# A change to a kernel

A Trainium2 kernel in Tile for eight cores. Each change is traced through the code before it is run; then its result is given, and at the end why.

## The inputs

From the reference program:

~~~python
kernel_name = 'mk_xattn_seq_d2_seqx_r4_41b850'
~~~

The reference program's inputs, by name, type and shape, before any split over the cores:

~~~text
x: bfloat16 [8, 512, 256]
ctx_1024: bfloat16 [8, 1024, 256]
L0_xattn_W_qkv: bfloat16 [768, 256]
L0_xattn_b_qkv: bfloat16 [768]
L0_xattn_W_o: bfloat16 [256, 256]
L0_xattn_b_o: bfloat16 [256]
L0_xattn_ln_gamma: bfloat16 [256]
L0_xattn_ln_beta: bfloat16 [256]
L1_xattn_Wq: bfloat16 [256, 256]
L1_xattn_bq: bfloat16 [256]
L1_xattn_Wk: bfloat16 [256, 256]
L1_xattn_bk: bfloat16 [256]
L1_xattn_Wv: bfloat16 [256, 256]
L1_xattn_bv: bfloat16 [256]
L1_xattn_Wo: bfloat16 [256, 256]
L1_xattn_bo: bfloat16 [256]
L1_xattn_ln_gamma: bfloat16 [256]
L1_xattn_ln_beta: bfloat16 [256]
~~~

## The kernel

This version passes the check below. Lines that stand in the diff are not repeated here, as marked.

~~~python
import concourse.bass as bass
# ... lines 2 to 336 stand in the diff
~~~

## The check

Each version is built for the chip and then run in the instruction-level simulator with its race detector on. The run must end, and the outputs must be finite and agree with the reference within bounds. A version can fail by a data race, a semaphore race, a deadlock, NaN or inf, wrong values, a read of memory that it has not written, or a refusal by the build. The simulator fills memory that was never written with NaN and refuses most reads of bytes that still belong to an earlier tile. Tile gives a tile its slot at its first write; tiles of one tag take their slots in the order in which the code first writes them, while other ready work may be reordered; a deadlock over slots is found when the kernel is built.

## Change 1, to the kernel above

~~~diff
--- before.py
+++ after.py
@@ -2,335 +2,407 @@
 from concourse import mybir
 BF = mybir.dt.bfloat16
 F32 = mybir.dt.float32
+I32 = mybir.dt.int32
 ALU = mybir.AluOpType
 ACTF = mybir.ActivationFunctionType
 AX = mybir.AxisListType
+ET = mybir.EngineType
 ALL8 = ("core_a", "core_b", "hbm")
 GROUPS = [list(range(8))]
+TWO_ONES = 1.003662109375
 def input_shard_spec():
     return {"x": (ALL8, None, None), "ctx_1024": (ALL8, None, None)}
 def kernel(tc, ins, outs):
+    from contextlib import ExitStack
+    import struct
     nc = tc.nc
     P = 128
-    NQT, NKT = 4, 8
-    QB = 256
-    from contextlib import ExitStack
+    NQT, NKT, QB = 4, 8, 256
+    two_ones = struct.unpack("<f", struct.pack("<I", 0x3F803F80))[0]
+    V, A, G, T, S = nc.vector, nc.scalar, nc.gpsimd, nc.tensor, nc.sync
     with ExitStack() as es:
         const = es.enter_context(tc.tile_pool(name="const", bufs=1))
         work = es.enter_context(tc.tile_pool(name="work", bufs=2))
         pp = es.enter_context(tc.tile_pool(name="pp", bufs=6))
         psS = es.enter_context(tc.tile_pool(name="psS", bufs=2, space=bass.MemoryType.PSUM))
-        psA = es.enter_context(tc.tile_pool(name="psA", bufs=2, space=bass.MemoryType.PSUM))
         psM = es.enter_context(tc.tile_pool(name="psM", bufs=2, space=bass.MemoryType.PSUM))
-        V, A, G, T, S = nc.vector, nc.scalar, nc.gpsimd, nc.tensor, nc.sync
+        es.enter_context(tc.manual_schedule(engines={ET.PE, ET.Activation, ET.DVE, ET.SP}))
+        ct = lambda shape, dt, name: const.tile(shape, dt, name=name)
+        wt = lambda shape, dt, name: work.tile(shape, dt, name=name, tag=name)
+        wqkv = [ct([P, 2, 256], BF, f"wqkv{i}") for i in range(3)]
+        wsrc = ins["L0_xattn_W_qkv"][:, :].rearrange("(t p) c -> p t c", p=P)
+        ctx = [ct([P, 4, 256], BF, f"ctx{i}") for i in range(2)]
+        csrc = ins["ctx_1024"][0, :, :].rearrange("(p t) c -> p t c", p=P)
+        xs = [ct([P, 2, 256], BF, f"xs{i}") for i in range(2)]
+        xsrc = ins["x"][0, :, :].rearrange("(p t) c -> p t c", p=P)
+        S.dma_start(out=ctx[0][:], in_=csrc[:, 0:4, :])
+        A.dma_start(out=wqkv[1][:], in_=wsrc[:, 2:4, :])
+        S.dma_start(out=xs[0][:], in_=xsrc[:, 0:2, :])
+        A.dma_start(out=wqkv[0][:], in_=wsrc[:, 0:2, :])
+        S.dma_start(out=ctx[1][:], in_=csrc[:, 4:8, :])
+        A.dma_start(out=wqkv[2][:], in_=wsrc[:, 4:6, :])
         A.preload_act_table_set("natural_log_exp_and_others")
-        wqkv = const.tile([P, 6, 256], BF, name="wqkv")
-        wsrc = ins["L0_xattn_W_qkv"][:, :].rearrange("(t p) c -> p t c", p=P)
-        ctx = const.tile([P, NKT, 256], BF, name="ctx")
-        csrc = ins["ctx_1024"][0, :, :].rearrange("(p t) c -> p t c", p=P)
-        xs = const.tile([P, NQT, 256], BF, name="xs")
-        xsrc = ins["x"][0, :, :].rearrange("(p t) c -> p t c", p=P)
-        S.dma_start(out=ctx[:, 0:4, :], in_=csrc[:, 0:4, :])
-        A.dma_start(out=wqkv[:, 2:4, :], in_=wsrc[:, 2:4, :])
-        S.dma_start(out=ctx[:, 4:8, :], in_=csrc[:, 4:8, :])
-        A.dma_start(out=wqkv[:, 0:2, :], in_=wsrc[:, 0:2, :])
-        S.dma_start(out=xs[:, :, :], in_=xsrc)
-        A.dma_start(out=wqkv[:, 4:6, :], in_=wsrc[:, 4:6, :])
-        ident = const.tile([P, P], BF, name="ident")
+        ident = ct([P, P], BF, "ident")
         G.memset(ident[:], 1.0)
         G.affine_select(out=ident[:], in_=ident[:], compare_op=ALU.is_equal, fill=0.0, base=0,
                         pattern=[[-1, P]], channel_multiplier=1)
-        brow = const.tile([32, P], BF, name="brow")
-        G.memset(brow[:], 0.0)
-        padv = lambda r: brow[r:r + 4, :].rearrange("g (j e) -> g j e", e=32)[:, :, 0:16]
-        hsrc = lambda ap: ap.rearrange("(g j d) -> g j d", j=4, d=16)
+        u32 = lambda ap: ap.bitcast(F32)
+        brow = ct([32, P], BF, "brow")
+        G.memset(u32(brow[:]), 0.0)
         bqkv = ins["L0_xattn_b_qkv"]
-        S.dma_start(out=padv(0), in_=hsrc(bqkv[0:256]))
-        S.dma_start(out=padv(4), in_=hsrc(bqkv[256:512]))
-        A.dma_start(out=padv(8), in_=hsrc(ins["L1_xattn_bq"][:]))
-        A.dma_start(out=padv(12), in_=hsrc(ins["L1_xattn_bk"][:]))
         csplit = lambda ap: ap.rearrange("(c p) -> c p", p=P)
-        S.dma_start(out=brow[16:18, :], in_=csplit(ins["L1_xattn_ln_gamma"][:]))
-        S.dma_start(out=brow[18:20, :], in_=csplit(ins["L1_xattn_ln_beta"][:]))
-        A.dma_start(out=brow[20:22, :], in_=csplit(bqkv[512:768]))
-        A.dma_start(out=brow[22:24, :], in_=csplit(ins["L1_xattn_bv"][:]))
-        wo0 = const.tile([P, 2, 256], BF, name="wo0")
-        S.dma_start(out=wo0[:], in_=ins["L0_xattn_W_o"][:, :].rearrange("(t p) c -> p t c", p=P))
-        w1 = {}
-        for n, eng in (("Wk", S), ("Wv", A), ("Wq", S), ("Wo", A)):
-            w1[n] = const.tile([P, 2, 256], BF, name="w1" + n)
-            eng.dma_start(out=w1[n][:], in_=ins["L1_xattn_" + n][:, :].rearrange("(t p) c -> p t c", p=P))
+        def padded_bias(row, src):
+            d = brow[row:row + 4, :]
+            s = src.rearrange("(a j e d) -> a e j d", a=2, j=4, e=2)
+            for a in range(2):
+                for e in range(2):
+                    r = row + 2 * a + e
+                    G.dma_start(out=brow[r:r + 1, :].rearrange("o (j e d) -> o j e d", e=2, d=16)[:, :, e, :], in_=s[a:a + 1, e, :, :])
+        padded_bias(0, bqkv[0:256])
+        G.dma_start(out=brow[8:10, :], in_=csplit(bqkv[256:512]))
+        wqT = [ct([P, 2, 2, 2, 4, 2, 16], BF, f"wqT{l}") for l in range(2)]
+        G.memset(u32(wqT[0][:].rearrange("p c a e j f d -> p (c a e j f d)")), 0.0)
+        vaug = [[ct([P, 16, 32], BF, f"vaug{l}_{k}") for k in range(NKT)] for l in range(2)]
+        for k in range(NKT):
+            G.memset(u32(vaug[0][k][:])[:, :, 8:16], two_ones)
+        padded_bias(4, ins["L1_xattn_bq"][:])
+        G.dma_start(out=brow[10:12, :], in_=csplit(ins["L1_xattn_bk"][:]))
+        G.dma_start(out=brow[16:18, :], in_=csplit(ins["L1_xattn_ln_gamma"][:]))
+        G.dma_start(out=brow[18:20, :], in_=csplit(ins["L1_xattn_ln_beta"][:]))
+        G.dma_start(out=brow[20:22, :], in_=csplit(bqkv[512:768]))
+        G.dma_start(out=brow[22:24, :], in_=csplit(ins["L1_xattn_bv"][:]))
+        S.dma_start(out=xs[1][:], in_=xsrc[:, 2:4, :])
+        wo = [ct([P, 2, 256], BF, f"wo{l}") for l in range(2)]
+        S.dma_start(out=wo[0][:], in_=ins["L0_xattn_W_o"][:, :].rearrange("(t p) c -> p t c", p=P))
+        w1 = {"Wo": wo[1]}
+        for n in ("Wk", "Wv", "Wq"):
+            w1[n] = ct([P, 2, 256], BF, "w1" + n)
+        for n in ("Wk", "Wv", "Wq", "Wo"):
+            S.dma_start(out=w1[n][:], in_=ins["L1_xattn_" + n][:, :].rearrange("(t p) c -> p t c", p=P))
         bc = {}
-        for n, key, eng in (("g0", "L0_xattn_ln_gamma", S), ("b0", "L0_xattn_ln_beta", A),
-                            ("bo0", "L0_xattn_b_o", S), ("bo1", "L1_xattn_bo", A)):
-            bc[n] = const.tile([P, 256], BF, name="bc_" + n)
-            eng.dma_start(out=bc[n][:], in_=ins[key][:].partition_broadcast(P))
-        eps = const.tile([P, 1], F32, name="eps")
-        V.memset(eps[:], 1e-5)
-        ones = const.tile([P, P], F32, name="ones")
+        for n, key in (("bo0", "L0_xattn_b_o"), ("g0", "L0_xattn_ln_gamma"), ("b0", "L0_xattn_ln_beta"), ("bo1", "L1_xattn_bo")):
+            bc[n] = ct([P, 256], BF, "bc_" + n)
+            S.dma_start(out=bc[n][:], in_=ins[key][:].partition_broadcast(P))
+        ones = ct([P, P], F32, "ones")
         G.memset(ones[:], 1.0)
-        def padded(name):
-            t = const.tile([P, 2, 4, 4, 32], BF, name=name)
-            G.memset(t[:], 0.0)
-            return t
-        wkT0, wqT0 = padded("wkT0"), padded("wqT0")
-        vaug = [const.tile([P, NKT, 16, 32], BF, name=f"vaug{l}") for l in range(2)]
+        G.memset(u32(wqT[1][:].rearrange("p c a e j f d -> p (c a e j f d)")), 0.0)
+        wop = [ct([P, 2, 4, 4, 32], BF, f"wop{l}") for l in range(2)]
         for l in range(2):
-            G.memset(vaug[l][:], 0.0)
-            G.memset(vaug[l][:, :, :, 16:17], 1.0)
-        wkT1, wqT1 = padded("wkT1"), padded("wqT1")
-        biasT = const.tile([P, 32], F32, name="biasT")
-        bps = psM.tile([P, 32], BF, name="bps", tag="m")
-        T.transpose(bps[:], brow[:], ident[0:32, 0:32])
-        V.tensor_copy(biasT[:], bps[:])
-        evac_i = [0]
-        def copy(out, in_, eng=None):
-            (eng or V).tensor_copy(out, in_) if eng is not A else A.copy(out, in_)
-        def transpose_in(src, ntile, name, engs):
-            dst = const.tile([P, 2, ntile * P], BF, name=name)
-            k = 0
-            for h0 in range(0, ntile, 4):
-                for c in range(2):
-                    ps = psS.tile([P, 4 * P], BF, name="tp", tag="s")
-                    for i in range(4):
-                        T.transpose(ps[:, i * P:(i + 1) * P], src[:, h0 + i, c * P:(c + 1) * P], ident[:])
-                    copy(dst[:, c, h0 * P:(h0 + 4) * P], ps[:], engs[k % len(engs)])
-                    k += 1
-            return dst
-        def wT_padded(src, off, dst, eng):
-            for c in range(2):
-                ps = psM.tile([P, 256], BF, name="wtp", tag="m")
+            G.memset(u32(wop[l][:].rearrange("p o g j e -> p (o g j e)")), 0.0)
+        for k in range(NKT):
+            G.memset(u32(vaug[1][k][:])[:, :, 8:16], two_ones)
+        biasT = ct([P, 32], F32, "biasT")
+        def copy(out, in_, eng):
+            A.copy(out, in_) if eng is A else eng.tensor_copy(out, in_)
+        ctxT = [ct([P, 2, 512], BF, f"ctxT{i}") for i in range(2)]
+        xT = [ct([P, 2, QB], BF, f"xT{i}") for i in range(2)]
+        kT = [[ct([P, 1024], BF, f"kT{l}_{a}") for a in range(2)] for l in range(2)]
+        qT = [[[ct([P, QB], BF, f"qT{l}_{b}_{g}") for g in range(4)] for b in range(2)] for l in range(2)]
+        def mtile(n, dt):
+            return psM.tile([P, n], dt, name="mt", tag="m")
+        def stile(n, dt):
+            return psS.tile([P, n], dt, name="st_", tag="s")
+        def t_ctx(i, c, eng, alloc=mtile):
+            ps = alloc(512, BF)
+            for k in range(4):
+                T.transpose(ps[:, k * P:(k + 1) * P], ctx[i][:, k, c * P:(c + 1) * P], ident[:])
+            copy(ctxT[i][:, c, :], ps[:], eng)
+        def t_x(i, eng, alloc=mtile):
+            ps = alloc(512, BF)
+            for c in range(2):
+                for k in range(2):
+                    T.transpose(ps[:, (2 * c + k) * P:(2 * c + k + 1) * P], xs[i][:, k, c * P:(c + 1) * P], ident[:])
+            copy(xT[i][:].rearrange("p c q -> p (c q)"), ps[:], eng)
+        def t_w(src, dst, eng, alloc=mtile):
+            ps = alloc(512, BF)
+            for c in range(2):
                 for o in range(2):
-                    T.transpose(ps[:, o * P:(o + 1) * P], src[:, off + o, c * P:(c + 1) * P], ident[:])
-                copy(dst[:, c, :, :, 0:16], ps[:].rearrange("p (g j d) -> p g j d", j=4, d=16), eng)
-        def wT_plain(src, off, name, eng):
-            dst = const.tile([P, 2, 256], BF, name=name)
-            for c in range(2):
-                ps = psM.tile([P, 256], BF, name="wtp", tag="m")
+                    T.transpose(ps[:, (2 * c + o) * P:(2 * c + o + 1) * P], src[:, o, c * P:(c + 1) * P], ident[:])
+            copy(dst[:].rearrange("p c o -> p (c o)"), ps[:], eng)
+        def t_wq(src, dst, engs, alloc=mtile):
+            ps = alloc(512, BF)
+            for c in range(2):
                 for o in range(2):
-                    T.transpose(ps[:, o * P:(o + 1) * P], src[:, off + o, c * P:(c + 1) * P], ident[:])
-                copy(dst[:, c, :], ps[:], eng)
-            return dst
-        def wo_padded(src, name):
-            tmp = const.tile([P, 2, 4, 4, 32], BF, name=name + "p")
-            G.memset(tmp[:], 0.0)
-            for o in range(2):
-                G.tensor_copy(tmp[:, o, :, :, 0:16], src[:, o, :].rearrange("p (g j d) -> p g j d", j=4, d=16))
-            dst = const.tile([P, 4, 256], BF, name=name)
-            for g in range(4):
-                ps = psM.tile([P, 256], BF, name="wtp", tag="m")
-                for o in range(2):
-                    T.transpose(ps[:, o * P:(o + 1) * P], tmp[:, o, g, :, :].rearrange("p j e -> p (j e)"), ident[:])
-                V.tensor_copy(dst[:, g, :], ps[:])
-            return dst
-        def proj_k(l, g, wT, kT, scale, bcol, engs):
-            for h in range(2):
-                ps = psM.tile([P, 512], F32, name="kps", tag="m")
-                for c in range(2):
-                    T.matmul(ps[:], wT[:, c, g, :, :].rearrange("p j e -> p (j e)"), ctxT[:, c, h * 512:(h + 1) * 512],
-                             start=(c == 0), stop=(c == 1))
-                bias_evac(kT[:, h * 512:(h + 1) * 512], ps[:], scale, bcol, engs[h % len(engs)])
-        def bias_evac(out, ps, scale, bcol, eng):
-            b = biasT[:, bcol:bcol + 1]
+                    T.transpose(ps[:, (2 * c + o) * P:(2 * c + o + 1) * P], src[:, o, c * P:(c + 1) * P], ident[:])
+            v = ps[:].rearrange("p (n j e d) -> p n j e d", n=4, j=4, e=2)
+            for e in range(2):
+                d = dst[:].rearrange("p c a e j f d -> p (c a) e j f d")
+                copy(d[:, :, e, :, e, :], v[:, :, :, e, :], engs[e])
+        def evac(out, ps, scale, b, eng):
             if eng is A:
-                if scale is None:
-                    A.activation(out, ps, ACTF.Identity, bias=b)
-                else:
-                    A.activation(out, ps, ACTF.Identity, bias=b, scale=scale)
+                A.activation(out, ps, ACTF.Identity, bias=b, scale=(1.0 if scale is None else scale))
             elif scale is None:
                 V.tensor_scalar(out, ps, b, None, ALU.add)
             else:
                 V.tensor_scalar(out, ps, scale, b, ALU.mult, ALU.add)
-        def proj_q(g, wT, srcT, n, dst, scale, bcol, eng):
-            ps = psM.tile([P, n], F32, name="qps", tag="m")
-            for c in range(2):
-                T.matmul(ps[:], wT[:, c, g, :, :].rearrange("p j e -> p (j e)"), srcT[:, c, :n], start=(c == 0), stop=(c == 1))
-            bias_evac(dst, ps[:], scale, bcol, eng)
-        def proj_v(l, kt, wT, scale, eng):
-            ps = psM.tile([P, 256], F32, name="vps", tag="m")
-            for c in range(2):
-                T.matmul(ps[:], ctxT[:, c, kt * P:(kt + 1) * P], wT[:, c, :], start=(c == 0), stop=(c == 1))
-            o = vaug[l][:, kt, :, 0:16]
-            i = ps[:].rearrange("p (h d) -> p h d", d=16)
+        def proj_k(l, a, h, w, scale, bcol, eng, alloc=mtile):
+            ps = alloc(512, F32)
+            for c in range(2):
+                T.matmul(ps[:], w[:, c, a * P:(a + 1) * P], ctxT[h][:, c, :], start=(c == 0), stop=(c == 1))
+            evac(kT[l][a][:, h * 512:(h + 1) * 512], ps[:], scale, biasT[:, bcol + a:bcol + a + 1], eng)
+        def proj_q(l, b, g, srcT, scale, bcol, eng, alloc=mtile):
+            ps = alloc(QB, F32)
+            for c in range(2):
+                T.matmul(ps[:], wqT[l][:, c, g // 2, g % 2].rearrange("p j f d -> p (j f d)"), srcT[:, c, :],
+                         start=(c == 0), stop=(c == 1))
+            evac(qT[l][b][g][:], ps[:], scale, biasT[:, bcol + g:bcol + g + 1], eng)
+        def proj_v(l, kt, w, scale, eng, alloc=mtile):
+            ps = alloc(256, F32)
+            i = kt // 4
+            for c in range(2):
+                T.matmul(ps[:], ctxT[i][:, c, (kt % 4) * P:(kt % 4 + 1) * P], w[:, c, :], start=(c == 0), stop=(c == 1))
+            o = vaug[l][kt][:, :, 0:16]
+            v = ps[:].rearrange("p (h d) -> p h d", d=16)
             if scale is None:
-                copy(o, i, eng)
+                copy(o, v, eng)
             else:
-                V.tensor_scalar(o, i, scale, None, ALU.mult)
-        kT = [[const.tile([P, 1024], BF, name=f"kT{l}_{g}") for g in range(4)] for l in range(2)]
-        qT = [[const.tile([P, 512], BF, name=f"qT{l}_{g}") for g in range(4)] for l in range(2)]
-        ctxT = transpose_in(ctx, NKT, "ctxT", [V, A])
-        wT_padded(wqkv, 2, wkT0, V)
-        wT_padded(wqkv, 0, wqT0, A)
-        xT = transpose_in(xs, NQT, "xT", [V, A])
-        for g in range(4):
-            proj_k(0, g, wkT0, kT[0][g], None, 4 + g, [V, A] if g == 0 else [V])
-            proj_q(g, wqT0, xT, 512, qT[0][g][:], None, g, A if g == 0 else V)
-            if g == 0:
-                wvT0 = wT_plain(wqkv, 4, "wvT0", V)
-                for kt in range(NKT):
-                    proj_v(0, kt, wvT0, None, V)
-        onT = {}
-        def attention(l, blk, q0, qn):
-            steps = [(g, kp, hp) for g in range(4) for kp in range(4) for hp in range(2)]
-            S_t, P_t, acc = {}, {}, {}
-            o = work.tile([P, 4, qn], BF, name="onT", tag="onT")
-            def scores(i):
-                g, kp, hp = steps[i]
-                st = psS.tile([P, 2, 2, qn], F32, name="st", tag="s")
-                S_t[i] = st
-                for kk in range(2):
+                V.tensor_scalar(o, v, scale, None, ALU.mult)
+        units = [(l, b, g, kp, j) for l in range(2) for b in range(2) for g in range(4) for kp in range(4) for j in range(4)]
+        sizes = [3] * 84 + [2, 2]
+        steps, p0 = [], 0
+        for n in sizes:
+            steps.append(list(range(p0, p0 + n)))
+            p0 += n
+        S_t, P_t, acc, onT = {}, {}, {}, {}
+        where = {}
+        def scores(s):
+            st = psS.tile([P, 3, 2, QB], F32, name="st", tag="s")
+            S_t[s] = st
+            for kk in range(2):
+                for i, u in enumerate(steps[s]):
+                    l, b, g, kp, j = units[u]
                     kt = kp * 2 + kk
-                    for jj in range(2):
-                        j = hp * 2 + jj
-                        T.matmul(st[:, jj, kk, :], kT[l][g][32 * j:32 * j + 32, kt * P:(kt + 1) * P],
-                                 qT[l][g][32 * j:32 * j + 32, q0:q0 + qn], start=True, stop=True)
-            def pv(i):
-                g, kp, hp = steps[i]
-                if kp == 0 and hp == 0:
-                    acc[g] = psA.tile([P, qn], F32, name="acc", tag="acc")
-                for kk in range(2):
+                    T.matmul(st[:, i, kk, :], kT[l][g // 2][32 * j:32 * j + 32, kt * P:(kt + 1) * P],
+                             qT[l][b][g][32 * j:32 * j + 32, :], start=True, stop=True)
+        def expo(s):
+            n = len(steps[s])
+            pt = pp.tile([P, 3, 2, QB], BF, name="pt", tag="pt")
+            A.activation(pt[:, 0:n], S_t[s][:, 0:n], ACTF.Exp, scale=0.25)
+            for i, u in enumerate(steps[s]):
+                where[u] = (pt, i)
+        def norm(l, b, g):
+            a = acc[(l, b, g)]
+            t1 = wt([P, QB // 32, 32], F32, "t1")
+            V.transpose(t1[:].rearrange("p b e -> p (b e)"), a[:])
+            rec = wt([P, QB // 32, 1], F32, "rec")
+            V.reciprocal(rec[:], t1[:, :, 16:17])
+            t2 = wt([P, QB // 32, 32], BF, "t2")
+            V.tensor_tensor(t2[:], t1[:], rec[:].to_broadcast([P, QB // 32, 32]), ALU.mult)
+            V.transpose(onT[(l, b)][:, g, :], t2[:].rearrange("p b e -> p (b e)"))
+        def pv(us):
+            fin = []
+            for u in us:
+                l, b, g, kp, j = units[u]
+                if kp == 0 and j == 0:
+                    if g == 0:
+                        onT[(l, b)] = ct([P, 4, QB], BF, f"onT{l}_{b}")
+                    acc[(l, b, g)] = mtile(QB, F32)
+                if kp == 3 and j == 3:
+                    fin.append((l, b, g))
+            for kk in range(2):
+                for u in us:
+                    l, b, g, kp, j = units[u]
+                    pt, i = where[u]
                     kt = kp * 2 + kk
-                    for jj in range(2):
-                        j = hp * 2 + jj
-                        T.matmul(acc[g][32 * j:32 * j + 32, :], vaug[l][:, kt, 4 * g + j, :], P_t[i][:, jj, kk, :],
-                                 start=(kt == 0), stop=(kt == NKT - 1))
-                if kp == 3 and hp == 1:
-                    norm(g)
-            def norm(g):
-                t1 = work.tile([P, qn // 32, 32], F32, name="t1", tag="t1")
-                V.transpose(t1[:].rearrange("p b e -> p (b e)"), acc[g][:])
-                rec = work.tile([P, qn // 32, 1], F32, name="rec", tag="rec")
-                V.reciprocal(rec[:], t1[:, :, 16:17])
-                t2 = work.tile([P, qn // 32, 32], BF, name="t2", tag="t2")
-                V.tensor_tensor(t2[:], t1[:], rec[:].to_broadcast([P, qn // 32, 32]), ALU.mult)
-                V.transpose(o[:, g, :], t2[:].rearrange("p b e -> p (b e)"))
-            scores(0)
-            for i in range(len(steps)):
-                if i + 1 < len(steps):
-                    scores(i + 1)
-                P_t[i] = pp.tile([P, 2, 2, qn], BF, name="pt", tag="pt")
-                A.activation(P_t[i][:], S_t[i][:], ACTF.Exp, scale=0.25)
-                pv(i)
-            return o
-        def out_proj(o, woT, t):
-            ps = psM.tile([P, 256], F32, name="yps", tag="m")
+                    h = (g // 2) * 8 + 2 * j + g % 2
+                    T.matmul(acc[(l, b, g)][32 * j:32 * j + 32, :], vaug[l][kt][:, h, :], pt[:, i, kk, :],
+                             start=(kt == 0), stop=(kt == NKT - 1))
+            for f in fin:
+                norm(*f)
+        def out_proj(o, w, t):
+            ps = mtile(256, F32)
             for g in range(4):
-                T.matmul(ps[:], o[:, g, t * P:(t + 1) * P], woT[:, g, :], start=(g == 0), stop=(g == 3))
+                T.matmul(ps[:], o[:, g, t * P:(t + 1) * P], w[:, g, :], start=(g == 0), stop=(g == 3))
             return ps
-        def bo_fold(woT_plain, bvcol, bcast, scale, name):
-            lhs = const.tile([P, 2, P], BF, name=name + "l")
-            for c in range(2):
-                V.tensor_copy(lhs[:, c, :], biasT[:, bvcol + c:bvcol + c + 1].to_broadcast([P, P]))
-            ps = psM.tile([P, 256], F32, name="bops", tag="m")
-            for c in range(2):
-                T.matmul(ps[:], lhs[:, c, :], woT_plain[:, c, :], start=(c == 0), stop=(c == 1))
-            t = const.tile([P, 256], F32, name=name)
+        woT = [ct([P, 4, 256], BF, f"woT{l}") for l in range(2)]
+        woTp = [ct([P, 2, 256], BF, f"woTp{l}") for l in range(2)]
+        bof = [ct([P, 256], F32, f"bof{l}") for l in range(2)]
+        def wo_pad(l, src):
+            for o in range(2):
+                for a in range(2):
+                    G.tensor_copy(wop[l][:, o, 2 * a:2 * a + 2, :, 0:16].rearrange("p e j d -> p j e d"),
+                                  src[:, o, a * P:(a + 1) * P].rearrange("p (j e d) -> p j e d", e=2, d=16))
+        def t_wo(l, gs, eng):
+            ps = mtile(512, BF)
+            for k, g in enumerate(gs):
+                for o in range(2):
+                    T.transpose(ps[:, (2 * k + o) * P:(2 * k + o + 1) * P], wop[l][:, o, g].rearrange("p j e -> p (j e)"), ident[:])
+            copy(woT[l][:, gs[0]:gs[0] + 2, :].rearrange("p g o -> p (g o)"), ps[:], eng)
+        bvl = [ct([P, 2, P], BF, f"bvl{l}") for l in range(2)]
+        def bo_fold(l, scale, bcast):
+            ps = mtile(256, F32)
+            for c in range(2):
+                V.tensor_copy(bvl[l][:, c, :], biasT[:, 20 + 2 * l + c:21 + 2 * l + c].to_broadcast([P, P]))
+            for c in range(2):
+                T.matmul(ps[:], bvl[l][:, c, :], woTp[l][:, c, :], start=(c == 0), stop=(c == 1))
             if scale is None:
-                V.tensor_tensor(t[:], ps[:], bcast[:], ALU.add)
+                V.tensor_tensor(bof[l][:], ps[:], bcast[:], ALU.add)
             else:
-                V.scalar_tensor_tensor(t[:], ps[:], scale, bcast[:], ALU.mult, ALU.add)
-            return t
-        def rstd_of(mv, name):
-            lnv = work.tile([P, 2, 1], F32, name=name + "l", tag=name + "l")
-            A.activation(lnv[:], mv[:, :, 1:2], ACTF.Ln, bias=eps[:])
-            r = work.tile([P, 2, 1], F32, name=name, tag=name)
-            A.activation(r[:], lnv[:], ACTF.Exp, scale=-0.5)
-            return r
-        o_blk = attention(0, 0, 0, QB)
-        wo0T = wo_padded(wo0, "wo0T")
-        wo0Tp = wT_plain(wo0, 0, "wo0Tp", V)
-        bo0f = bo_fold(wo0Tp, 20, bc["bo0"], None, "bo0f")
-        xb0 = const.tile([P, NQT, 256], F32, name="xb0")
-        for t in range(NQT):
-            G.tensor_tensor(xb0[:, t, :], xs[:, t, :], bo0f[:], ALU.add)
-        gam, ngam = {}, {}
-        tern = {}
+                V.scalar_tensor_tensor(bof[l][:], ps[:], scale, bcast[:], ALU.mult, ALU.add)
+        xb0 = [ct([P, 256], F32, f"xb0_{t}") for t in range(NQT)]
+        xb1 = [ct([P, 256], F32, f"xb1_{t}") for t in range(NQT)]
+        gam, tern = {}, {}
         def quant(n):
-            part = const.tile([P, 1], F32, name="part" + n)
+            part = ct([P, 1], F32, "part" + n)
             V.tensor_reduce(part[:], w1[n][:].rearrange("p t c -> p (t c)"), AX.X, ALU.add, apply_absolute_value=True)
-            ps = psM.tile([P, 1], F32, name="gps", tag="m")
+            ps = mtile(1, F32)
             T.matmul(ps[:], ones[:], part[:], start=True, stop=True)
-            gm = const.tile([P, 1], F32, name="gam" + n)
+            gm = ct([P, 1], F32, "gam" + n)
             V.tensor_scalar(gm[:], ps[:], 1.0 / 65536, None, ALU.mult)
-            thr = const.tile([P, 2], F32, name="thr" + n)
+            thr = ct([P, 2], F32, "thr" + n)
             V.tensor_scalar(thr[:, 0:1], gm[:], 1e-5, 0.5, ALU.add, ALU.mult)
             V.tensor_scalar(thr[:, 1:2], gm[:], 1e-5, -0.5, ALU.add, ALU.mult)
-            lt = work.tile([P, 2, 256], BF, name="lt", tag="lt")
+            lt = wt([P, 2, 256], BF, "lt")
             V.tensor_scalar(lt[:], w1[n][:], thr[:, 1:2], None, ALU.is_lt)
-            tr = const.tile([P, 2, 256], BF, name="tern" + n)
-            V.scalar_tensor_tensor(tr[:].rearrange("p t c -> p (t c)"), w1[n][:].rearrange("p t c -> p (t c)"), thr[:, 0:1],
-                                   lt[:].rearrange("p t c -> p (t c)"), ALU.is_gt, ALU.subtract)
+            tr = ct([P, 2, 256], BF, "tern" + n)
+            fl = lambda t: t[:].rearrange("p t c -> p (t c)")
+            V.scalar_tensor_tensor(fl(tr), fl(w1[n]), thr[:, 0:1], fl(lt), ALU.is_gt, ALU.subtract)
             gam[n], tern[n] = gm, tr
-        for n in ("Wk", "Wv", "Wq", "Wo"):
-            quant(n)
-        wT_padded(tern["Wk"], 0, wkT1, V)
-        wvT1 = wT_plain(tern["Wv"], 0, "wvT1", V)
-        wT_padded(tern["Wq"], 0, wqT1, V)
-        for g in range(4):
-            proj_k(1, g, wkT1, kT[1][g], gam["Wk"][:], 12 + g, [V])
-        for kt in range(NKT):
-            proj_v(1, kt, wvT1, gam["Wv"][:], V)
-        wo1T = wo_padded(tern["Wo"], "wo1T")
-        wo1Tp = wT_plain(tern["Wo"], 0, "wo1Tp", V)
-        bo1f = bo_fold(wo1Tp, 22, bc["bo1"], gam["Wo"][:], "bo1f")
-        x1b = const.tile([P, NQT, 256], F32, name="x1b")
-        def mid(blk, o):
-            zs, mv = [], work.tile([P, 2, 2], F32, name="mv", tag="mv")
+        def rstd(var, name):
+            v = wt([P, 2, 1], F32, name + "v")
+            V.tensor_scalar(v[:], var, 1e-5, None, ALU.add)
+            y = wt([P, 2, 1], F32, name + "y")
+            V.tensor_scalar(y[:].bitcast(I32), v[:].bitcast(I32), -0.5, float(0x5F3759DF), ALU.mult, ALU.add)
+            for _ in range(3):
+                a = wt([P, 2, 1], F32, name + "a")
+                V.tensor_tensor(a[:], y[:], y[:], ALU.mult)
+                V.tensor_tensor(a[:], a[:], v[:], ALU.mult)
+                V.tensor_scalar(a[:], a[:], -0.5, 1.5, ALU.mult, ALU.add)
+                y2 = wt([P, 2, 1], F32, name + "z")
+                V.tensor_tensor(y2[:], y[:], a[:], ALU.mult)
+                y = y2
+            return y
+        mid = {}
+        def mid0(b):
+            o, mv, zs = onT[(0, b)], wt([P, 2, 2], F32, "mv"), []
             for tt in range(2):
-                t = blk * 2 + tt
-                ps = out_proj(o, wo0T, tt)
-                z = work.tile([P, 256], F32, name=f"z{tt}", tag=f"z{tt}")
-                V.tensor_tensor(z[:], ps[:], xb0[:, t, :], ALU.add)
-                st = work.tile([P, 6], F32, name="st6", tag="st6")
+                ps = out_proj(o, woT[0], tt)
+                z = wt([P, 256], F32, f"z{tt}")
+                V.tensor_tensor(z[:], ps[:], xb0[2 * b + tt][:], ALU.add)
+                st = wt([P, 6], F32, "st6")
                 V.bn_stats(st[:], z[:])
                 V.bn_aggr(mv[:, tt, :], st[:])
                 zs.append(z)
-            r0 = rstd_of(mv, "r0")
-            mv1 = work.tile([P, 2, 2], F32, name="mv1", tag="mv1")
-            x1s = []
+            r0 = rstd(mv[:, :, 1:2], "r0")
+            mid[b] = (zs, mv, r0)
+        def mid1(b):
+            zs, mv, r0 = mid[b]
+            mv1, x1s = wt([P, 2, 2], F32, "mv1"), []
             for tt in range(2):
-                t = blk * 2 + tt
-                x1 = work.tile([P, 256], F32, name=f"x1{tt}", tag=f"x1{tt}")
+                x1 = wt([P, 256], F32, f"x1{tt}")
                 V.tensor_scalar(x1[:], zs[tt][:], mv[:, tt, 0:1], r0[:, tt, :], ALU.subtract, ALU.mult)
                 V.tensor_tensor(x1[:], x1[:], bc["g0"][:], ALU.mult)
                 V.tensor_tensor(x1[:], x1[:], bc["b0"][:], ALU.add)
-                G.tensor_tensor(x1b[:, t, :], x1[:], bo1f[:], ALU.add)
-                st = work.tile([P, 6], F32, name="st7", tag="st7")
+                st = wt([P, 6], F32, "st7")
                 V.bn_stats(st[:], x1[:])
                 V.bn_aggr(mv1[:, tt, :], st[:])
                 x1s.append(x1)
-            r1 = rstd_of(mv1, "r1")
-            xnT = work.tile([P, 2, QB], BF, name="xnT", tag="xnT")
+            r1 = rstd(mv1[:, :, 1:2], "r1")
             xns = []
             for tt in range(2):
-                xn = work.tile([P, 256], BF, name=f"xn{tt}", tag=f"xn{tt}")
+                xn = wt([P, 256], BF, f"xn{tt}")
                 V.tensor_scalar(xn[:], x1s[tt][:], mv1[:, tt, 0:1], r1[:, tt, :], ALU.subtract, ALU.mult)
                 xns.append(xn)
-            for c in range(2):
-                ps = psM.tile([P, QB], BF, name="xtp", tag="m")
+                G.tensor_tensor(xb1[2 * b + tt][:], x1s[tt][:], bof[1][:], ALU.add)
+            mid[b] = xns
+        def mid2(b):
+            xns = mid[b]
+            xnT = wt([P, 2, QB], BF, "xnT")
+            for c in range(2):
+                ps = mtile(QB, BF)
                 for tt in range(2):
                     T.transpose(ps[:, tt * P:(tt + 1) * P], xns[tt][:, c * P:(c + 1) * P], ident[:])
                 V.tensor_scalar(xnT[:, c, :], ps[:], biasT[:, 16 + c:17 + c], biasT[:, 18 + c:19 + c], ALU.mult, ALU.add)
-            for g in range(4):
-                proj_q(g, wqT1, xnT, QB, qT[1][g][:, blk * QB:(blk + 1) * QB], gam["Wq"][:], 8 + g, V)
-        mid(0, o_blk)
-        o_blk = attention(0, 1, QB, QB)
-        mid(1, o_blk)
+            mid[b] = xnT
         outv = outs[0][:, :, :].rearrange("r (p t) c -> p r t c", p=P)
-        def finish(blk, o):
-            y = const.tile([P, 512], BF, name=f"y{blk}")
+        def finish(b):
+            y = ct([P, 512], BF, f"y{b}")
             for tt in range(2):
-                ps = out_proj(o, wo1T, tt)
-                V.scalar_tensor_tensor(y[:, tt * 256:(tt + 1) * 256], ps[:], gam["Wo"][:], x1b[:, blk * 2 + tt, :], ALU.mult, ALU.add)
-            every = const.tile([P, 8, 512], BF, name=f"every{blk}")
+                ps = out_proj(onT[(1, b)], woT[1], tt)
+                V.scalar_tensor_tensor(y[:, tt * 256:(tt + 1) * 256], ps[:], gam["Wo"][:], xb1[2 * b + tt][:], ALU.mult, ALU.add)
+            every = ct([P, 8, 512], BF, f"every{b}")
             with tc.collective(replica_groups=GROUPS, shared_outs=[every[:]], sems=1) as cc:
                 (recv,) = cc.sems
                 cc.remote_dma_broadcast_einops(every[:], y[:], remote_sem=recv, repeat="R p f -> S p R f")
                 cc.wait_inc(recv, 16, acquire=[every[:]])
             for r0 in range(0, 8, 4):
-                (S if r0 else A).dma_start(out=outv[:, r0:r0 + 4, blk * 2:blk * 2 + 2, :],
+                S.dma_start(out=outv[:, r0:r0 + 4, b * 2:b * 2 + 2, :],
                             in_=every[:, r0:r0 + 4, :].rearrange("p r (t c) -> p r t c", c=256))
-        o_blk = attention(1, 0, 0, QB)
-        finish(0, o_blk)
-        o_blk = attention(1, 1, QB, QB)
-        finish(1, o_blk)
+        wkT = [ct([P, 2, 256], BF, f"wkT{l}") for l in range(2)]
+        wvT = [ct([P, 2, 256], BF, f"wvT{l}") for l in range(2)]
+        t_ctx(0, 0, V, stile)
+        t_ctx(0, 1, A, stile)
+        t_w(wqkv[1], wkT[0], V)
+        t_x(0, A)
+        bps = mtile(32, BF)
+        T.transpose(bps[:], brow[:], ident[0:32, 0:32])
+        V.tensor_copy(biasT[:], bps[:])
+        t_wq(wqkv[0], wqT[0], [V, A])
+        proj_k(0, 0, 0, wkT[0], None, 8, V, stile)
+        proj_q(0, 0, 0, xT[0], None, 0, A, stile)
+        scores(0)
+        t_ctx(1, 0, V)
+        t_ctx(1, 1, A)
+        t_w(wqkv[2], wvT[0], V)
+        scores(1)
+        proj_k(0, 0, 1, wkT[0], None, 8, A)
+        bg = {}
+        def at(m, *fs):
+            bg.setdefault(m, []).extend(fs)
+        F = lambda f, *a: (lambda: f(*a))
+        vf = lambda l, kt, w, sc: F(proj_v, l, kt, w, sc, V)
+        at(0, *[vf(0, kt, wvT[0], None) for kt in range(4)], None)
+        at(1, vf(0, 4, wvT[0], None), vf(0, 5, wvT[0], None), F(proj_q, 0, 0, 1, xT[0], None, 0, V), None)
+        at(2, vf(0, 6, wvT[0], None), vf(0, 7, wvT[0], None), None, F(proj_q, 0, 0, 2, xT[0], None, 0, V), F(proj_k, 0, 1, 0, wkT[0], None, 8, V))
+        at(3, F(proj_k, 0, 1, 1, wkT[0], None, 8, V), F(proj_q, 0, 0, 3, xT[0], None, 0, V))
+        at(4, F(t_x, 1, V), F(t_w, wo[0], woTp[0], V))
+        at(5, F(proj_q, 0, 1, 0, xT[1], None, 0, V), F(proj_q, 0, 1, 1, xT[1], None, 0, V), F(wo_pad, 0, wo[0]))
+        at(6, F(proj_q, 0, 1, 2, xT[1], None, 0, V), F(proj_q, 0, 1, 3, xT[1], None, 0, V))
+        at(7, F(t_wo, 0, [0, 1], V), F(t_wo, 0, [2, 3], V))
+        def xb():
+            bo_fold(0, None, bc["bo0"])
+            for t in range(NQT):
+                G.tensor_tensor(xb0[t][:], xs[t // 2][:, t % 2, :], bof[0][:], ALU.add)
+        at(8, xb, F(quant, "Wk"))
+        at(9, lambda: t_w(tern["Wk"], wkT[1], V), F(quant, "Wv"))
+        at(10, lambda: t_w(tern["Wv"], wvT[1], V))
+        at(11, F(quant, "Wq"))
+        at(12, F(mid0, 0))
+        at(13, lambda: t_wq(tern["Wq"], wqT[1], [V, V]), F(quant, "Wo"), lambda: wo_pad(1, tern["Wo"]))
+        def bo1():
+            t_w(tern["Wo"], woTp[1], V)
+            bo_fold(1, gam["Wo"][:], bc["bo1"])
+        k1 = lambda a, h: (lambda: proj_k(1, a, h, wkT[1], gam["Wk"][:], 10, V))
+        v1 = lambda kt: (lambda: proj_v(1, kt, wvT[1], gam["Wv"][:], V))
+        q1 = lambda b, g: (lambda: proj_q(1, b, g, mid[b], gam["Wq"][:], 4, V))
+        at(14, bo1, F(mid1, 0))
+        at(15, k1(0, 0), k1(0, 1))
+        at(16, F(mid2, 0), v1(0))
+        at(17, q1(0, 0), v1(1), v1(2))
+        at(18, v1(3), v1(4), v1(5))
+        at(19, v1(6), v1(7), q1(0, 1))
+        at(20, k1(1, 0), k1(1, 1))
+        at(21, q1(0, 2), q1(0, 3))
+        at(23, F(mid0, 1))
+        at(24, F(mid1, 1), F(t_wo, 1, [0, 1], V), F(t_wo, 1, [2, 3], V))
+        at(26, F(mid2, 1))
+        at(27, q1(1, 0), q1(1, 1))
+        at(28, q1(1, 2), q1(1, 3))
+        at(34, F(finish, 0))
+        ns = len(steps)
+        for m in range(0, ns // 2):
+            expo(2 * m)
+            if 2 * m + 2 < ns:
+                scores(2 * m + 2)
+            fs = bg.get(m, [])
+            h = fs.index(None) if None in fs else (len(fs) + 1) // 2
+            fs = [f for f in fs if f is not None]
+            for f in fs[:h]:
+                f()
+            expo(2 * m + 1)
+            if 2 * m + 3 < ns:
+                scores(2 * m + 3)
+            pv(steps[2 * m] + steps[2 * m + 1])
+            for f in fs[h:]:
+                f()
+        finish(1)
~~~

### Trace

**1. The diff, hunk by hunk.**
- Header: adds `I32`, `ET`, `TWO_ONES`. The local `two_ones` comes from bits 0x3F803F80.
- Pools: `psA` is gone and `psM` ("m", 2 slots) now also holds `acc`. `psS` ("s", 2 slots) holds [P,3,2,256] F32. PE, Activation, DVE and SP enter `manual_schedule`.
- Loads: `wqkv`, `ctx` and `xs` are split, `brow` gets a new row map, and small loads move to Pool.
- Layout: K is unpadded (`kT[l][a]`), Q is padded (`wqT`), and `vaug` is one tile per key block with ones in columns 16 to 31.
- Attention: one stream of 256 units in 86 steps, with `bg` work inserted by index.
- `rstd` becomes a bit trick with Newton steps. `mid` splits in three, `finish` stores from SP.

**2. PSUM space.** A score tile is 3·2·256·4 = 6144 bytes, three banks, and two of them take six. An "m" tile is at most 512 F32 = one bank, and two take two. The sum is eight of eight, an exact fit.

**3. Do score matmuls from different row tiles meet in one bank?** `st[:, i, kk, :]` is 1 KiB, so bank i holds kk=0 and kk=1 of one unit, hence one `j`. Step 0 has j=0,1,2 in banks 0,1,2; step 1 has j=3,0,1 in three other banks. The second `start=True` in a bank clears bits, but nothing accumulates there. Within one score tile this is closed by the index `i`.

**4. Do the `acc` groups survive interleaving?** The Trainium skill's PSUM page says `first_mm` clears the bank on the quadrants written. `acc[...][32 * j:32 * j + 32, :]` gives each j its own quadrant. In the first pv (units 0 to 5) j=0 receives kt 0, 2, 1, 3, so kt=0 comes first. A pv spanning kp 2 and 3 gives 4, 6, 5, 7, so kt=7 is last.

**5. Can two "m" slots deadlock now that `acc` lives there?** While one `acc` is live, each background function writes one tile and evacuates it on V before the next. At m=2 the units are 12 to 17: both `acc[(0,0,0)]` and `acc[(0,0,1)]` are live. The preceding `vf` tiles were evacuated by V instructions already issued, so the second slot comes free. `norm` then releases the first `acc`, and `proj_q` follows it in `fs[h:]`. A strict ring would hand a background tile the held `acc` slot, but slots come from a free pool. Every wait points back in program order, so no cycle forms. The "s" prologue uses tiles 1 to 4 for `t_ctx`, `proj_k` and `proj_q`, all evacuated before `scores(0)` and `scores(1)` need them. `scores(2)` follows `expo(0)`.

**6. Is every score operand written before it is read?**
- Step 2 holds u=8 (kp=2, keys 512 on); `proj_k(0, 0, 1, ...)` is issued before the loop.
- u=16 (g=1) is in step 5, issued at m=1 after `expo(3)`. `at(1)` has its `None` after `proj_q`, so h=3 and the projection precedes it.
- u=32 is step 10, m=4; K for a=1 is at m=2 and 3, Q at m=2. u=48 is step 16, m=7; Q is at m=3.
- u=64 is step 21, m=9; Q block 1 is at m=5 and 6.
- u=128 is step 42, at the start of m=20; K is at 15, Q at 17. u=144 is m=23, Q at 19. u=160 is step 53, m=25; K is at 20, Q at 21.
- u=192 is step 64, m=31; Q is at 27 and 28.

**7. And every PV operand?** pv at m=0 covers kt 0 to 3, and `at(0)` puts all four before `None`. At m=1 kt 4 and 5 precede pv; at m=2 kt 6 and 7 do, with h=2. Layer 1 begins at m=21, and `v1(7)` is at 19. The last pv (m=42) uses steps 84 and 85 with two units each; 84·3+4 = 256, and `pt[:, 0:n]` matches `S_t[s][:, 0:n]`.

**8. Later stages.** Block 0 of layer 0 ends with u=63 in m=10; `mid0` is at 12, after `t_wo` at 7 and `xb` at 8. `bo1` precedes `mid1` at m=14, so `bof[1]` is written for the Pool add. Block 1 ends in m=21 and `mid0` is at 23. u=191 ends in m=31 and `finish(0)` is at 34, with `woT[1]` from m=24.

**9. Does the head map agree?** K strip j of half a holds heads 8a+2j and 8a+2j+1. `wqT` is zeroed and filled only where f equals e, so `qT` for g=2a+e selects head 8a+2j+e. `h = (g // 2) * 8 + 2 * j + g % 2` reads the same head from V. `wo_pad` uses `2 * a:2 * a + 2` as e, again g. The bias pad writes row 2a+e at (j, e, d). Columns 8/10 for K, 0/4 for Q, 16 to 19 for norm and 20/22 for V match the row loads.

**10. Ones and uninitialised columns.** Viewed as F32, columns 8 to 15 are BF columns 16 to 31, and 0x3F803F80 is two BF ones. Columns 0 to 15 come from `proj_v`, so all 32 are written. `t1[:, :, 16:17]` is the denominator. Rows 16 to 31 of `onT` become one and meet zero rows of `woT`, since `wop` was zeroed. The unused `TWO_ONES` has a different value but is never read.

**11. `t_wq` reads one PSUM bank from V and A. A collision?** That page says two engines reading one bank and quadrant raise an error. Both reads are of the tile `ps`, and Tile serializes two engines' accesses to one bank of one tensor. Fixing issue order does not remove the generated waits. Closed.

**12. `rstd`.** For v=1.0 the integer 1065353216 times -0.5 plus 1597463007 gives about 1064786400, roughly 0.966 as a float. The Trainium skill's VectorE page gives integer operands FP32 compute, so rounding is tens of units in the last place, harmless before three Newton steps. With two slots, the third `z` tile overwrites the first, last read in trip two. Variance plus 1e-5 is positive.

**13. Operands, space, collective.** Pool only touches SBUF. V never takes two PSUM tensors. Both scalars in `evac` are F32. Large SBUF items (`vaug` 16 KiB, `every` 16 KiB, `pt` 18 KiB) leave ample room. The SP stores follow `cc.wait_inc`, with nothing PE, A or V needs behind them. How the builder places the collective's own signals under manual order is not printed.

**14. Weighing.** No fault emerged. The riskiest new access is `acc` sharing "m" with background tiles, closed by V's evacuation and `norm` always preceding the next need in program order. A smaller risk is the collective inside the manual schedule. The forecast is a pass.

Verdict before the run: it passes the check (chance of passing: 77 in 100).

### Result

The version passed the check.

## Why change 1 passed

A near version read memory that it had not written, or went out of bounds:

~~~text
concourse.bass_interp.WorkerFailure: Worker process crashed during simulation: 1 (exit code 1), 2 (exit code 1), 3 (exit code 1), 4 (exit code 1), 5 (exit code 1), 6 (exit code 1), 7 (exit code 1), 8 (exit code 1)
Worker 1 raised RuntimeError: Attempt to read data for sbuf tensor vaug0_3_141 (id: 20) accessed memory that's partially uninitialized
(The other workers' errors are in this exception's `raised`, and on stderr.)
~~~

From that version to this one:

~~~diff
--- before.py
+++ after.py
@@ -352,7 +352,7 @@
         F = lambda f, *a: (lambda: f(*a))
         vf = lambda l, kt, w, sc: F(proj_v, l, kt, w, sc, V)
-        at(0, *[vf(0, kt, wvT[0], None) for kt in range(4)], F(proj_q, 0, 0, 1, xT[0], None, 0, V))
-        at(1, *[vf(0, kt, wvT[0], None) for kt in range(4, 8)])
-        at(2, F(proj_q, 0, 0, 2, xT[0], None, 0, V), F(proj_k, 0, 1, 0, wkT[0], None, 8, V))
+        at(0, *[vf(0, kt, wvT[0], None) for kt in range(4)], None)
+        at(1, vf(0, 4, wvT[0], None), vf(0, 5, wvT[0], None), F(proj_q, 0, 0, 1, xT[0], None, 0, V), None)
+        at(2, vf(0, 6, wvT[0], None), vf(0, 7, wvT[0], None), None, F(proj_q, 0, 0, 2, xT[0], None, 0, V), F(proj_k, 0, 1, 0, wkT[0], None, 8, V))
         at(3, F(proj_k, 0, 1, 1, wkT[0], None, 8, V), F(proj_q, 0, 0, 3, xT[0], None, 0, V))
         at(4, F(t_x, 1, V), F(t_w, wo[0], woTp[0], V))
@@ -396,5 +396,6 @@
                 scores(2 * m + 2)
             fs = bg.get(m, [])
-            h = (len(fs) + 1) // 2
+            h = fs.index(None) if None in fs else (len(fs) + 1) // 2
+            fs = [f for f in fs if f is not None]
             for f in fs[:h]:
                 f()
~~~

The easiest place to break is the first PV pass. Code appended to `bg` is emitted around `pv(steps[2 * m] + steps[2 * m + 1])`, and the reader depends on the writer only if the writer is emitted before the reader.

At m=0 the pass takes units 0 to 5. Units 0 to 3 have kp=0 and units 4 and 5 have kp=1, so it reads `vaug[0][0]` to `vaug[0][3]`. The near version lists five functions there, and `h = (len(fs) + 1) // 2` is 3. Only kt 0, 1 and 2 are projected before `pv`; kt=3 follows it. The Pool memset had filled columns 16 to 31 of that tile, and columns 0 to 15 were unwritten. This fits the message, which names `vaug0_3_141` as "partially uninitialized".

The passing version puts `None` after the four projections, and `h = fs.index(None) if None in fs else (len(fs) + 1) // 2` makes h=4. At m=1, units 6 to 11 read kt 2 to 5; kt 4 and 5 come first, with h=3, which also places `proj_q` for g=1 before `scores(5)`. At m=2, units 12 to 17 need kt 6 and 7 (and 0 and 1 for g=1), and h=2 covers them.

The rule comes from the code and the message.

On a chip. No chip run of this version is shown, and a pass in the simulator leaves that open.

The trace in hindsight. Step 7 decided it: it placed all four projections before `None` at m=0, then recounted m=1 and m=2, which are exactly the lines the near version lacks. Step 14 ranked "`acc` sharing "m"" as riskiest, while the printed failure lay at step 7's place.

Step 5 is false in "each background function writes one tile": `mid0`, `mid2` and `finish` each write two "m" tiles, `bo1` two, and `mid1` and `wo_pad` none. The two-tile functions evacuate the first before writing the second, so its conclusion stands.

Step 5's "slots come from a free pool" is borne out for this program: in a strict ring the tile of kt 5 at m=1 would need the slot of `acc[(0, 0, 0)]`, which `norm` frees only at m=2, and the build would have found that deadlock. Step 13's unprinted placement of the collective's signals was open; the pass shows that this program builds and runs, not the general rule.

To carry over. When background work is split around a consumer by list position, compute the split for each trip and check that every tile the consumer reads there is written by a function emitted before it. A tile half filled by a memset still counts as unwritten in the other half.
